# A change to a kernel

A Trainium2 kernel in raw Bass. Each change is traced through the code before it is run; then its result is given, and at the end why.

## The inputs

From the reference program:

~~~python
kernel_name = 'mk_decoder_postln_d1_seqx_r8_a140e9'
~~~

The reference program's inputs, by name, type and shape:

~~~text
x: float32 [32, 100, 128]
ctx_1024: float32 [32, 1444, 128]
L0_attn_W_r: float32 [128, 128]
L0_attn_b_r: float32 [128]
L0_attn_W_k: float32 [128, 128]
L0_attn_b_k: float32 [128]
L0_attn_W_v: float32 [128, 128]
L0_attn_b_v: float32 [128]
L0_attn_W_g: float32 [128, 128]
L0_attn_b_g: float32 [128]
L0_attn_W_o: float32 [128, 128]
L0_attn_b_o: float32 [128]
L0_attn_decay: float32 [16, 1, 1]
L0_attn_eta: float32 [16, 1, 1]
L0_attn_time_mix_r: float32 [1, 1, 128]
L0_attn_time_mix_k: float32 [1, 1, 128]
L0_attn_time_mix_v: float32 [1, 1, 128]
L0_attn_time_mix_g: float32 [1, 1, 128]
L0_attn_gn_weight: float32 [128]
L0_attn_gn_bias: float32 [128]
L0_xattn_Wq: float32 [128, 128]
L0_xattn_bq: float32 [128]
L0_xattn_Wk: float32 [128, 128]
L0_xattn_bk: float32 [128]
L0_xattn_Wv: float32 [128, 128]
L0_xattn_bv: float32 [128]
L0_xattn_Wo: float32 [128, 128]
L0_xattn_bo: float32 [128]
L0_ffn_gate_w: float32 [8, 128]
L0_ffn_gate_b: float32 [8]
L0_ffn_w1: float32 [8, 128, 128]
L0_ffn_b1: float32 [8, 128]
L0_ffn_w2: float32 [8, 128, 128]
L0_ffn_b2: float32 [8, 128]
L0_ffn_w3: float32 [8, 128, 128]
L0_ffn_b3: float32 [8, 128]
~~~

## The kernel

This version passes the check below. Parts that the changes do not touch are left out, as marked.

~~~python
from contextlib import ExitStack
import concourse.bass as bass
from concourse import mybir
F32 = mybir.dt.float32
BF16 = mybir.dt.bfloat16
I32 = mybir.dt.int32
U32 = mybir.dt.uint32
ALU = mybir.AluOpType
ACT = mybir.ActivationFunctionType
AX = mybir.AxisListType
RMAX = bass.bass_isa.ReduceOp.max
B, T, C = 32, 100, 128
H, D = 16, 8
S = 1444
E = 8
G = 4
NG = B // G
GT = G * T
# ... lines 19 to 38 left out
UNITS = tuple(u for lo, hi in SPANS for u in (*((w, c) for c in range(lo, hi) for w in (1, 2)),
                                              *((0, c) for c in range(lo, hi))))
FIRST = tuple(3 * lo for lo, _ in SPANS)
KV_UP_TO = tuple(3 * lo + 2 * (hi - lo) for lo, hi in SPANS)
ROWS = tuple((CW * lo, min(CW * hi, T)) for lo, hi in SPANS)
# ... lines 44 to 56 left out
def span_of(t):
    return next(k for k, (_, hi) in enumerate(ROWS) if t < hi)
# ... lines 59 to 83 left out
NI = NG * E
def prepared_at(n):
    return E * (n - 1) - E // 2 if n > 1 else -3
BANKS = 7
# ... lines 88 to 91 left out
assert RING_LEN % BANKS == 0
LENT = (T_OUT,)
X2T_AT, LOGITS_AT, CWT_AT = 2, 4, 10
LENT_LAST = (X2T_AT, LOGITS_AT, T_OUT, CWT_AT)
# ... lines 96 to 100 left out
def exps_of(t, lent=LENT):
    first = entry(t, 0, lent) % BANKS
# ... lines 103 to 105 left out
def tables(lent):
    exps = tuple((t, lo, hi) for t in range(KT) for lo, hi in exps_of(t, lent))
    freed = {entry(t, g, lent): k + 1 for k, (t, lo, hi) in enumerate(exps) for g in range(lo, hi)}
    return exps, freed, {t: k + 1 for k, (t, _, _) in enumerate(exps)}
EXPS, FREED_BY, EXPS_TO = tables(LENT)
EXPS_LAST, FREED_BY_LAST, EXPS_TO_LAST = tables(LENT_LAST)
NX = len(EXPS)
OUT_ENTRY = lent_entry(T_OUT)
def rows_of(t):
    return LAST if t == KT - 1 else 128
def build(nc, xT, xT_b, ctxT, Wrkvg, mix, WoT, vec_c, bias_t, dec_in, eta_in,
          Wq, Wk, Wv, Wxo, gate_wT, gate_b, dec_all_in, headsel_in, mask_in, w1, w2, w3, b12, b3, ident_in, iota_in, out):
    with ExitStack() as ctx:
        def sb(name, shape, dt=F32):
            return ctx.enter_context(nc.sbuf_tensor(name, shape, dt))
        def sem(name):
# ... lines 122 to 128 stand in the diff
        mixc_s = sb("mixc_s", [C, 4])
        wo_s = sb("wo_s", [C, C])
        wog = sb("wog", [C, C])
        vecc = sb("vecc", [C, 10])
        bo2 = sb("bo2", [C, 1])
        bias_s = sb("bias_s", [T, C])
        dec = sb("dec", [128, Q4])
        root_eta = sb("root_eta", [128, Q4])
        wq_s = sb("wq_s", [C, C])
        wk_s = sb("wk_s", [C, C])
        wv_s = sb("wv_s", [C, C])
# ... lines 140 to 157 left out
        def view(off, n, dt=F32, rows=128):
            v = arena[0:rows, off:off + n]
            if dt != F32:
                v = v.bitcast(dt)
            return v
        at = [0]
        def carve(n):
            o = at[0]
            at[0] += n
            assert at[0] <= ARENA, at[0]
            return o
        def per_batch(v):
            return v.rearrange("p (b n) -> p b n", b=G)
        rkv = view(carve((T + 1) * 96), (T + 1) * 96).rearrange("p (t n) -> p t n", n=96)
        over_wkv = at[0]
        wkv = view(carve((T + 1) * 32), (T + 1) * 32).rearrange("p (t n) -> p t n", n=32)
        state = [view(carve(256), 256) for _ in range(2)]
        rprod = view(carve(256), 256)
        small = view(carve(128), 128)
        stage2 = at[0]
        gT = xo[:, 0:T * B]
        x2in = xo[0:T, :].rearrange("p (b n) -> p b n", b=B)
        at[0] = stage2
        ctx_s = [view(carve(S), S) for _ in range(2)]
        kbuf = [view(carve(S), S) for _ in range(2)]
        vbuf = [view(carve(KT * H * VW), KT * H * VW).rearrange("p (k h n) -> p k h n", k=KT, h=H) for _ in range(2)]
        dk = view(carve((T + 1) * 32), (T + 1) * 32).rearrange("p (t n) -> p t n", n=32)
        kk = view(carve(T * Q4), T * Q4).rearrange("p (t h) -> p t h", h=Q4)
        over_kT = at[0]
        kT = [view(carve(S), S) for _ in range(2)]
        vst = [view(carve(KT * H * VW), KT * H * VW).rearrange("p (k n) -> p k n", k=KT) for _ in range(2)]
        qT = view(carve(B * T), B * T)
        qbd = [view(carve(Q4 * T), Q4 * T).rearrange("p (j t) -> p j t", j=Q4) for _ in range(2)]
        at[0] += 576
        xTt = view(carve((T + 1) * B), (T + 1) * B)
        xb = xTt[:, 0:B * T]
        over_ctx = at[0]
        ctx_s.append(view(carve(S), S))
        at[0] = over_ctx
# ... lines 197 to 206 left out
        at[0] = over_kT
# ... lines 208 to 210 left out
        ev = [view(carve(CW * 32), CW * 32) for _ in range(NEV)]
        assert at[0] <= over_kT + 2 * S + 2 * KT * H * VW
        at[0] = over_kT + 2 * S + 2 * KT * H * VW
        ring = at[0]
        prod = [view(carve(320), 320).rearrange("p (h i j) -> p h i j", h=4, i=D) for _ in range(RING)]
# ... lines 216 to 225 left out
        at[0] = 0
        wkvT = view(carve(T * B), T * B)
        og = [view(carve(GT), GT) for _ in range(2)]
        x1T = [view(carve(GT), GT) for _ in range(2)]
        bst = view(carve(64), 64)
        bns1 = [view(carve(32), 32) for _ in range(2)]
        assert at[0] <= over_wkv
        at[0] = 0
        dif = [view(carve(UC), UC) for _ in range(2)]
        rmax = view(carve(2 * UC), 2 * UC)
        amax = view(carve(2 * UC), 2 * UC)
        assert at[0] <= over_wkv
        pexp = [view(carve(2 * UC), 2 * UC) for _ in range(NP // 2)]
        bvb = xo[:, 3400:3400 + T]
        wexp = [view(carve(E * C), E * C).rearrange("p (e n) -> p e n", e=E) for _ in range(3)]
        b12_s = view(carve(2 * E), 2 * E).rearrange("p (l e) -> p l e", l=2)
# ... lines 242 to 256 stand in the diff
        consts_in = sem("consts_in")
        experts_in = sem("experts_in")
        mixed_w = sem("mixed_w")
        xT_in = [sem(f"xT_in{i}") for i in range(4)]
        proj_done = sem("proj_done")
        evacuated = sem("evacuated")
        turned = sem("turned")
        sig_done = sem("sig_done")
        kv_squared = sem("kv_squared")
        norm2_ready = sem("norm2_ready")
# ... lines 267 to 333 left out
        g_posted = sem("g_posted")
        g_taken = sem("g_taken")
        g_chain = sem("g_chain")
        acc_copied = sem("acc_copied")
        kbound_ready = sem("kbound_ready")
        flag_ready = sem("flag_ready")
        x2_ready = sem("x2_ready")
        x2T_posted = sem("x2T_posted")
        x2T_ready = sem("x2T_ready")
        logits_posted = sem("logits_posted")
# ... lines 344 to 351 stand in the diff
        h1_posted = sem("h1_posted")
        h1_ready = sem("h1_ready")
        h2_posted = sem("h2_posted")
        h2_ready = sem("h2_ready")
        h3_posted = sem("h3_posted")
        h2_scaled = sem("h2_scaled")
        yT_ready = sem("yT_ready")
        y_posted = sem("y_posted")
        shift3 = sem("shift3")
        out_stored = [sem(f"out_stored{i}") for i in range(2)]
# ... lines 362 to 367 left out
        def scale_v(lo, hi):
            return nrm[:, 8 * lo:8 * hi].rearrange("p (t h) -> p t h", h=8)[:, :, Q4:].unsqueeze(3).broadcast_to(
                [128, hi - lo, Q4, D])
# ... lines 371 to 377 left out
            def link(ins):
                n[0] += 1
                ins.then_inc(sm, 1)
                eng.wait_ge(sm, base + n[0])
# ... lines 382 to 384 left out
        def _(sp):
# ... lines 386 to 389 left out
            for i, (lo, hi) in enumerate(XPARTS):
                sp.dma_start(xTt[:, 32 * (lo + 1):32 * (hi + 1)], xT[:, 32 * lo:32 * hi]).then_inc(xT_in[i], 16)
# ... lines 392 to 394 left out
            for dst, src in ((ident, ident_in), (iota, iota_in), (wo_s, WoT), (bias_s, bias_t),
# ... lines 396 to 425 left out
            sp.wait_ge(qabs_ready, NG)
# ... lines 427 to 430 left out
            def next_k(b, u):
                sp.wait_ge(scored, NS * (b + 1))
                sp.wait_ge(kbound_ready, b + 1)
                passed(sp)
                load_k(b + 2, u)
            def next_v(b, u):
                sp.wait_ge(pv_done, NU * (b + 1))
                passed(sp)
                load_v(b + 2, u)
            with sp.Fori(0, B // 2 - 1) as i:
# ... lines 441 to 456 stand in the diff
            with sp.If(redo):
                sp.wait_ge(pv_done, NU * B)
                with sp.Fori(0, B) as b:
                    sp.wait_ge(g_taken, b + 1)
                    passed(sp)
# ... lines 462 to 472 stand in the diff
                    spread_weights(g + 2)
                sp.wait_ge(out_ready, g + 1)
                sp.dma_start(out[g * G:(g + 1) * G].rearrange("b t n -> t b n"), fin[g % 2][:, :, :]
                             ).then_inc(out_stored[g % 2], 16)
            for u in range(2):
                sp.wait_ge(out_stored[u], 16 * (NG // 2))
        @block.tensor
        def _(pe):
            def keep_busy(n):
                for _ in range(n):
# ... lines 483 to 533 left out
            def output_projection(g, u):
                if g >= 2:
                    pe.wait_ge(og_ready, g - 1)
                nc.tensor.matmul(ps[:, u, 0:GT], wog[:], wkvT.rearrange("p (t b) -> p b t", b=B)[:, g * G:(g + 1) * G, :],
                                 start=True, stop=True
                                 ).then_inc(o_posted, 1)
            def tokens_first(g, u):
# ... lines 541 to 543 left out
                for b in range(G):
                    last = nc.tensor.transpose(ps[0:T, 2 + u, b * C:(b + 1) * C], og[u][:, b * T:(b + 1) * T], ident[:])
                last.then_inc(x1p_posted, 1)
            def channels_first(g, u):
# ... lines 548 to 550 left out
                for b in range(G):
                    last = nc.tensor.transpose(ps[:, 4 + u, b * T:(b + 1) * T], x1[:, g * G + b, :], ident[0:T, 0:T])
                last.then_inc(x1T_posted, 1)
            def q_projection(g, u):
# ... lines 555 to 557 left out
                nc.tensor.matmul(ps[:, 6, 0:GT], wq_s[:], x1T[u][:, :], start=True, stop=True).then_inc(q_posted, 1)
# ... lines 559 to 562 left out
            for k in range(NG + 3):
                if k >= 3:
                    channels_first(k - 3, (k - 3) % 2)
                if k < NG:
                    output_projection(k, k % 2)
                if 1 <= k <= NG:
# ... lines 569 to 571 left out
            def cross_out(bank):
                return nc.tensor.matmul(ps[0:T, bank, 0:C], attnT[:, 0:T], wxo_s[:], start=True, stop=True)
            def score(u, t, g, bank):
                m, lo = rows_of(t), 32 * g
                return nc.tensor.matmul(ps[0:m, bank, 0:4 * T], kT[u][lo:lo + 32, t * 128:t * 128 + m],
                                        qbd[u][lo:lo + 32, :, :], start=True, stop=True)
# ... lines 578 to 600 left out
                for n in (2 * t, 2 * t + 1):
                    pv_unit(u, n).then_inc(pv_done, 1)
            def post_out(b, bank):
                pe.wait_ge(quotients_ready, b + 1)
                cross_out(bank).then_inc(out_posted, 1)
            def turn_tokens(g, bank):
                for b in range(G):
                    last = nc.tensor.transpose(ps[:, bank, b * T:(b + 1) * T], x2[g % 2][:, b, :], ident[0:T, 0:T])
                return last
            def gate_logits(g, bank):
                for b in range(G):
# ... lines 612 to 633 stand in the diff
                p = e - BANKS
                if p >= 0:
                    if p == lent_entry(T_OUT, lent):
                        if not first:
                            pe.wait_ge(out_taken, b)
                    elif final and p == lent_entry(X2T_AT, lent):
                        pe.wait_ge(x2T_ready, 1)
                    elif final and p == lent_entry(LOGITS_AT, lent):
                        pe.wait_ge(logits_ready, 1)
                        pe.wait_ge(bound_taken, 1)
                    else:
# ... lines 645 to 647 left out
            def attention(b, u):
# ... lines 649 to 653 left out
                for t in range(KT):
                    if first and t == 1:
                        pe.wait_ge(q_ready, NG)
                    for g in range(4):
# ... lines 658 to 660 left out
                        score(u, t, g, entry(t, g, lent) % BANKS).then_inc(scored, 1)
# ... lines 662 to 668 left out
                    if t == T_OUT and not first:
                        bank_free(b, e)
                        post_out(b - 1, e % BANKS)
                    if t == X2T_AT:
                        bank_free(b, e)
                        transposed(0, e % BANKS)
                    if t == LOGITS_AT:
                        bank_free(b, e)
                        pe.wait_ge(kbound_ready, B)
                        nc.tensor.matmul(ps[0:H, e % BANKS, 128:128 + B], headsel[:], kbound[:, :], start=True, stop=True
                                         ).then_inc(bound_posted, 1)
                        logits(0, e % BANKS)
                    if t == CWT_AT:
                        bank_free(b, e)
# ... lines 683 to 689 stand in the diff
            with nc.Fori(1, B // 2 - 1, engines=[pe.engine], hint_back_edge=True) as i:
                attention(2 * i, 0)
                attention(2 * i + 1, 1)
            attention(B - 2, 0)
            attention(B - 1, 1)
            for t in (KT - 2, KT - 1):
                pv_tile(B - 1, 1, t)
            pe.wait_ge(flag_ready, 1)
            redo = pe.value_load(flags[0:1, 1:2], min_val=0, max_val=1)
            with pe.If(redo):
                with pe.Fori(0, B) as b:
# ... lines 701 to 713 left out
                                pe.wait_ge(g_dif, NU * b + n - SS + 1)
                            passed(pe)
                            scores(0, n).then_inc(g_score2, 1)
                        if n >= SS:
                            pe.wait_ge(g_exp, NU * b + n - SS + 1)
                            passed(pe)
                            pv_unit(0, n - SS).then_inc(g_pv, 1)
                    pe.wait_ge(g_quot, b + 1)
                    passed(pe)
                    cross_out(6).then_inc(g_posted, 1)
                pe.wait_ge(again, 3)
# ... lines 725 to 733 stand in the diff
                if i >= 2:
                    pe.wait_ge(h1_ready, i - 1)
                nc.tensor.matmul(ps[:, 2 + i % 2, 0:GT], wexp[0][:, i % E, :], x2T[i // E % 3][:, :], start=True,
# ... lines 737 to 744 stand in the diff
                                 stop=True).then_inc(h2_posted, 1)
            def layer3(i):
# ... lines 747 to 753 stand in the diff
                        pe.wait_ge(out_ready, g - 1)
                    passed(pe)
                    nc.tensor.matmul(y, b3_s[:, :], cwT[g % 2][:, :], start=True, stop=False)
                pe.wait_ge(h2_scaled, i + 1)
                nc.tensor.matmul(y, wexp[2][:, e, :], h2[i % 3][:, :], start=False, stop=(e == E - 1)
                                 ).then_inc(h3_posted, 1)
            def tokens_last(g):
                pe.wait_ge(yT_ready, g + 1)
                for b in range(G):
                    last = nc.tensor.transpose(ps[0:T, 6 + g % 2, b * C:(b + 1) * C], yT[g % 2][:, b * T:(b + 1) * T],
                                               ident[:])
                last.then_inc(y_posted, 1)
            pe.wait_ge(experts_in, 16 * 5)
            for i in range(NI + 3):
                if i < NI:
                    layer1(i)
                if i == 1:
                    post_out(B - 1, ACC)
                if 1 <= i <= NI:
# ... lines 773 to 782 stand in the diff
                        transposed(n)
                    if at == 5:
                        logits(n)
                if i >= E + 4 and i % E == 4:
                    tokens_last(i // E - 1)
            tokens_last(NG - 1)
        @block.scalar
        def _(act):
            def evacuate(i, w, c, after=True):
                t0, n = CHUNKS[c]
                act.wait_ge(proj_done, i + 1)
# ... lines 794 to 805 left out
            def square(k, after):
                lo, hi = ROWS[k]
# ... lines 808 to 812 left out
                nc.scalar.activation(sq[:, 0:64 * (hi - lo)].rearrange("p (t n) -> p t n", n=64),
                                     rkv[:, lo:hi, 32:96], ACT.Square).then_inc(kv_squared, 1)
            def root(k):
                lo, hi = ROWS[k]
                act.wait_ge(norm2_ready, k + 1)
                nc.scalar.activation(nrm[:, 8 * lo:8 * hi], nrm[:, 8 * lo:8 * hi], ACT.Sqrt).then_inc(norm_ready, 1)
# ... lines 819 to 893 left out
            def x1T_copy(g, u):
# ... lines 895 to 897 left out
                nc.scalar.activation(x1T[u][:, :], ps[:, 4 + u, 0:GT], ACT.Copy).then_inc(x1T_ready, 1)
# ... lines 899 to 903 left out
            def x1_norm(g, u):
# ... lines 905 to 909 left out
                for b in range(G):
                    last = nc.scalar.activation(x1[:, g * G + b, :], ps[0:T, 2 + u, b * C:(b + 1) * C], ACT.Identity,
# ... lines 912 to 914 left out
            def q_copy(g):
                act.wait_ge(q_posted, g + 1)
                nc.scalar.activation(qT[:, g * GT:(g + 1) * GT], ps[:, 6, 0:GT], ACT.Identity, bias=vecc[:, 0:1]
                                     ).then_inc(q_ready, 1)
            for k in range(NG + 4):
                if k >= 4:
                    q_copy(k - 4)
                if 2 <= k < NG + 2:
                    x1_std(k - 2)
                if 3 <= k < NG + 3:
                    x1T_copy(k - 3, (k - 3) % 2)
                if 2 <= k < NG + 2:
# ... lines 927 to 931 left out
            def exp_of(g):
                return nc.scalar.activation(pr[g % 2][:, :, :], lg[:, :, :], ACT.Exp)
            def std(o, done):
                act.wait_ge(var3, done)
                root_of(o).then_inc(std3, 1)
            def gate_exps(g):
                act.wait_ge(logits_ready, g + 1)
                exp_of(g).then_inc(gate_exp, 1)
            def exps(b):
                first, final = (isinstance(b, int) and b == k for k in (0, B - 1))
                for t, lo, hi in EXPS_LAST if final else EXPS:
                    m, bank = rows_of(t), entry(t, lo, LENT_LAST if final else LENT) % BANKS
                    if lo == 0 and not (first and t < 3):
                        act.wait_ge(pv_done, NU * b + 2 * (t - 3) + 2)
                    act.wait_ge(scored, NS * b + 4 * t + hi)
                    nc.scalar.activation(pexp[t % 3][0:m, 4 * T * lo:4 * T * hi].rearrange("p (a n) -> p a n", a=hi - lo),
                                         ps[0:m, bank:bank + hi - lo, 0:4 * T], ACT.Exp,
# ... lines 949 to 964 left out
            with act.If(redo):
                with act.Fori(0, B) as b:
                    for n in range(NU):
                        m = rows_of(n // 2)
                        act.wait_ge(g_dif, NU * b + n + 1)
                        if n >= NP:
                            act.wait_ge(g_pv, NU * b + n - NP + 1)
                        nc.scalar.activation(pexp[n // 2 % 3][0:m, n % 2 * UC:(n % 2 + 1) * UC], dif[n % 2][0:m, :], ACT.Exp,
                                             scale=float(D) ** -0.5).then_inc(g_exp, 1)
                act.wait_ge(again, 1)
                root_of(PRE)
# ... lines 976 to 982 stand in the diff
                    act.wait_ge(h2_posted, i - 1)
                nc.scalar.activation(h1[i % 2][:, :], ps[:, 2 + i % 2, 0:GT], ACT.Relu, bias=b12_s[:, 0, i % E:i % E + 1]
                                     ).then_inc(h1_ready, 1)
            def relu2(i):
                act.wait_ge(h2_posted, i + 1)
                if i >= 3:
                    act.wait_ge(h3_posted, i - 2)
                nc.scalar.activation(h2[i % 3][:, :], ps[:, 4 + i % 2, 0:GT], ACT.Relu, bias=b12_s[:, 1, i % E:i % E + 1]
                                     ).then_inc(h2_ready, 1)
            def write_out(g):
# ... lines 993 to 995 left out
                for b in range(G):
                    last = nc.scalar.activation(fin[g % 2][:, b, :], ps[0:T, 6 + g % 2, b * C:(b + 1) * C], ACT.Identity,
# ... lines 998 to 1001 left out
            for i in range(NI + 1):
# ... lines 1003 to 1006 left out
                for n in range(1, NG):
                    at = i - prepared_at(n)
                    if at == 1 and n > 1:
                        stats_done += 1
                        std(PRE, stats_done)
                    if at == 6:
# ... lines 1013 to 1019 left out
            write_out(NG - 1)
        @block.gpsimd
        def _(pool):
# ... lines 1023 to 1029 left out
            with pool.Else():
                for t in range(1, T + 1):
# ... lines 1032 to 1035 left out
                    nc.gpsimd.tensor_tensor(
                        rprods[t % 2].rearrange("p (h i j) -> p h i j", h=4, i=D),
                        state[t % 2].rearrange("p (h i j) -> p h i j", h=4, i=D),
                        rkv[:, t - 1, 0:32].rearrange("p (h d) -> p h d", d=D).unsqueeze(2).broadcast_to(
# ... lines 1040 to 1044 left out
                    nc.gpsimd.tensor_tensor(half[:, (t - 1) % HALVES, :, :], rp[:, :, 0:D // 2], rp[:, :, D // 2:D],
                                            ALU.add).then_inc(half_ready, 1)
            pool.wait_ge(xb_in, 16)
            for g in range(NG):
                pool.wait_ge(og_ready, g + 1)
                nc.gpsimd.tensor_tensor(og[g % 2][:, :], og[g % 2][:, :], xb[:, g * GT:(g + 1) * GT], ALU.add
# ... lines 1051 to 1061 left out
        def _(dve):
# ... lines 1063 to 1075 left out
            link(V.tensor_scalar(mixc_s[:], mix_s[:], -1.0, 1.0, ALU.mult, ALU.add))
            V.tensor_tensor(w_now[:, :, :], wrkvg[:, :, :], mix_s[:].unsqueeze(2).broadcast_to([C, 4, C]),
                            ALU.mult).then_inc(mixed_w, 1)
            V.tensor_tensor(w_prev[:, :, :], wrkvg[:, :, :], mixc_s[:].unsqueeze(2).broadcast_to([C, 4, C]),
# ... lines 1080 to 1085 left out
            def sum_squares(k):
                lo, hi = ROWS[k]
                dve.wait_ge(kv_squared, k + 1)
                V.tensor_reduce(nrm[:, 8 * lo:8 * hi], sq[:, 0:64 * (hi - lo)].rearrange("p (t d) -> p t d", d=D),
                                AX.X, ALU.add).then_inc(norm2_ready, 1)
            def norm(link, k, general):
                lo, hi = ROWS[k]
                n = hi - lo
                dve.wait_ge(norm_ready, k + 1)
                nv = nrm[:, 8 * lo:8 * hi]
# ... lines 1096 to 1100 left out
                if general:
                    link(V.tensor_tensor(nv2, nv2, root_eta[:].unsqueeze(1).broadcast_to([128, 2 * n, Q4]), ALU.mult))
                else:
                    eta4 = root_eta[:].unsqueeze(1).broadcast_to([128, n, Q4])
# ... lines 1105 to 1107 left out
                link(V.tensor_tensor(f, nv8[:, :, 0:Q4], pw[:, lo:hi, :], ALU.mult))
                link(V.tensor_tensor(nv8[:, :, 0:Q4], nv8[:, :, 0:Q4], pwi[:, lo + 1:hi + 1, :], ALU.mult))
                dve.wait_ge(turned, KV_UP_TO[k])
                link(V.tensor_tensor(dk[:, lo:hi, :].rearrange("p t (h d) -> p t h d", d=D),
                                     rkv[:, lo:hi, 32:64].rearrange("p t (h d) -> p t h d", d=D),
                                     f.unsqueeze(3).broadcast_to([128, n, Q4, D]), ALU.mult))
                m = 8 if general else Q4
                kv = rkv[:, lo:hi, 32:32 + D * m].rearrange("p t (h d) -> p t h d", d=D)
                V.tensor_tensor(kv, kv, nv8[:, :, 0:m].unsqueeze(3).broadcast_to([128, n, m, D]), ALU.mult).then_inc(normed, 1)
            def neighbours(link, k):
# ... lines 1118 to 1122 left out
                V.tensor_reduce(kk[:, a:b, :], tmp.rearrange("p t (h d) -> p t h d", d=D), AX.X, ALU.add
                                ).then_inc(kk_done, 1)
            dve.wait_ge(early_in, 16 * 4)
            V.tensor_copy(bvb, vecc[:, 9:10].broadcast_to([C, T])).then_inc(bv_spread, 1)
# ... lines 1127 to 1130 left out
            link(V.tensor_scalar(clip_test[:, 2, :], clip_test[:, 1, :], -1.0, 1.0, ALU.mult, ALU.add))
# ... lines 1132 to 1135 left out
            link(V.tensor_scalar(clip_test[:, 2, :], hd, -DEC_MIN, None, ALU.add))
# ... lines 1137 to 1141 left out
            link(V.tensor_scalar(dec_eff[:], dec[:], -1.0, clip_test[:, 1, 0:1], ALU.add, ALU.mult))
            link(V.tensor_scalar(pw[:, 1, :], dec_eff[:], 1.0, None, ALU.add))
            m = 1
            while m < T:
                w = min(m, T - m)
                link(V.tensor_tensor(pw[:, m + 1:m + 1 + w, :], pw[:, 1:1 + w, :],
                                     pw[:, m:m + 1, :].broadcast_to([128, w, Q4]), ALU.mult))
# ... lines 1149 to 1156 left out
            def over_i(v):
                return v.unsqueeze(2).broadcast_to([128, 4, D, D])
            def over_j(v):
                return v.unsqueeze(3).broadcast_to([128, 4, D, D])
            def head(v):
                return v.unsqueeze(2).broadcast_to([128, 4, D * D])
# ... lines 1163 to 1168 left out
            with dve.If(may_clip):
# ... lines 1170 to 1185 left out
                with dve.Fori(0, T) as t:
                    link, n = chained(dve, recur, t * N_STEP + 1)
                    link(V.tensor_tensor(pr4, st4[0], over_i(vec_of(rkv, t, 32)), ALU.mult))
                    link(V.tensor_reduce(pred, pr4, AX.X, ALU.add))
# ... lines 1190 to 1194 left out
                    link(V.tensor_reduce(small[:, 4:8], upd.rearrange("p (h n) -> p h n", h=4), AX.X, ALU.add))
# ... lines 1196 to 1201 left out
                    link(V.tensor_reduce(vec_of(wkv, t + 1, 0), pr4, AX.X, ALU.add))
                    assert n[0] == N_STEP, n
            with dve.Else():
# ... lines 1205 to 1207 left out
                def read_out(t):
                    dve.wait_ge(half_ready, t)
                    r = (t - 2) % HALVES
                    V.tensor_reduce(wkv[:, t - 1:t + 1, :], half[:, r:r + 2, :, :], AX.X, ALU.add).then_inc(read_done, 1)
                def scale_r(k):
                    lo, hi = ROWS[k]
                    dve.wait_ge(turned, FIRST[k] + 3 * (SPANS[k][1] - SPANS[k][0]))
                    r4 = rkv[:, lo:hi, 0:32].rearrange("p t (h d) -> p t h d", d=D)
                    V.tensor_tensor(r4, r4, pw[:, lo + 1:hi + 1, :].unsqueeze(3).broadcast_to([128, hi - lo, Q4, D]),
# ... lines 1217 to 1222 left out
                def at(tile, t, o):
                    return tile[:, t, o:o + 32].rearrange("p (h d) -> p h d", d=D)
                def step(t):
                    u, p, base = t % 2, prod[t % RING], STEPS * t + 2
                    dve.wait_ge(recur, base - 1)
                    V.tensor_tensor(p[:, :, :, 0:D], st4[u], over_i(at(dk, t + 1, 0)), ALU.mult).then_inc(recur, 1)
# ... lines 1229 to 1231 left out
                    V.tensor_tensor(up4, over_j(err), over_i(at(rkv, t, 32)), ALU.mult).then_inc(recur, 1)
                    V.scalar_tensor_tensor(p[:, :, :, D + 1], err, -1.0, kk[:, t, :].unsqueeze(2).broadcast_to(
# ... lines 1234 to 1240 left out
                    V.tensor_reduce(err, p[:, :, :, :], AX.X, ALU.add).then_inc(recur, 1)
                    if t > 1 and t % 2:
                        read_out(t - 1)
                def turns(lo, hi):
                    for i in range(lo, hi):
# ... lines 1246 to 1257 left out
                V.tensor_tensor(err, at(rkv, 0, 64), scale_v(0, 1).rearrange("p o h d -> p (o h) d"), ALU.mult).then_inc(recur, 1)
# ... lines 1259 to 1286 left out
            link(V.tensor_tensor(bo2[:], ps[:, 7, 0:1], vecc[:, 8:9], ALU.add))
            link(V.tensor_tensor(bias_s[:], ps[0:T, 7, 128:128 + C], bias_s[:], ALU.add))
# ... lines 1289 to 1313 left out
            def gated(g, u):
# ... lines 1315 to 1317 left out
                V.scalar_tensor_tensor(og[u][:, :], ps[:, u, 0:GT], bo2[:], gT[:, g * GT:(g + 1) * GT],
                                       ALU.add, ALU.mult).then_inc(og_ready, 1)
            def x1_stats(link, g, u):
                dve.wait_ge(x1p_posted, g + 1)
                o = 32 * u
                for b in range(G):
                    last = V.bn_stats(bns1[u][0:T, 6 * b:6 * b + 6], ps[0:T, 2 + u, b * C:(b + 1) * C])
                link(last)
                for b in range(G):
# ... lines 1327 to 1334 left out
            def q_max(g):
                dve.wait_ge(q_ready, g + 1)
                V.tensor_reduce(qabs[:, g * G:(g + 1) * G], qT[:, g * GT:(g + 1) * GT].rearrange(
                    "p (b t) -> p b t", b=G), AX.X, ALU.max, apply_absolute_value=True).then_inc(qabs_ready, 1)
            link, n = chained(dve, chain, base2)
            def spread_q(b, u):
                return V.tensor_tensor(qbd[u][:, :, :], qT[:, bass.ds(b * T, T)].unsqueeze(1).broadcast_to([C, Q4, T]),
                                       headmask[:].unsqueeze(2).broadcast_to([C, Q4, T]), ALU.mult)
            for k in range(NG + 4):
                if 2 <= k < NG + 2:
# ... lines 1345 to 1347 left out
                if k < NG:
                    gated(k, k % 2)
                if 1 <= k <= NG:
                    x1_stats(link, k - 1, (k - 1) % 2)
                if k == NG:
# ... lines 1353 to 1369 left out
            def quotients(link):
# ... lines 1371 to 1373 left out
                for e in range(2):
# ... lines 1375 to 1377 left out
                    last = V.tensor_tensor(dst, src, den.unsqueeze(3).broadcast_to([128, 2, 4, D]), ALU.mult)
                link(last)
                return V.transpose(attnT.rearrange("p (q n) -> p q n", n=32), attn.rearrange("p q a d -> p q (a d)"))
            def take_out(b, bank):
                return V.tensor_tensor(x2in[:, bass.ds(b, 1), :].rearrange("p o n -> p (o n)"), ps[0:T, bank, 0:C],
                                       x1[:, bass.ds(b, 1), :].rearrange("p o n -> p (o n)"), ALU.add)
            n_b = 5
            def add_bias(b, link):
                xb = x1[:, bass.ds(b, 1), :].rearrange("p o n -> p (o n)")
                link(V.tensor_tensor(xb, xb, bias_s[:], ALU.add))
            link3, n3 = chained(dve, ch3, 0)
            started = [0]
            def stats(link, src, o):
                for b in range(G):
                    last = V.bn_stats(sm3[:, o + 6 * b:o + 6 * b + 6], src(b))
                link(last)
                for b in range(G):
# ... lines 1395 to 1400 left out
            def wide(v, n):
                return v.unsqueeze(2).broadcast_to([T, G, n])
            std_of = {}
            def tokens(g):
                return lambda b: x2in[:, g * G + b, :]
            def stats_at(g):
                return POST if g == 1 else PRE
            def normalised(link, g):
                o = stats_at(g)
                link(V.reciprocal(sm3[:, o + 48:o + 52], sm3[:, o + 40:o + 44]))
                for b in range(G):
                    last = V.tensor_scalar(x2[g % 2][:, b, :], tokens(g)(b), sm3[:, o + 32 + 2 * b:o + 33 + 2 * b],
                                           sm3[:, o + 48 + b:o + 49 + b], ALU.subtract, ALU.mult)
                return last
            def tokens_out(g, bank):
                return V.tensor_copy(x2T[g % 3][:, :], ps[:, bank, 0:GT])
            def shifted(link, bank):
                link(V.tensor_tensor(lg[:, :, :], ps[0:T, bank, 0:G * E].rearrange("p (b e) -> p b e", b=G),
                                     gb_s[:].unsqueeze(1).broadcast_to([T, G, E]), ALU.add))
                link(V.tensor_reduce(sm3[:, 56:60], lg[:, :, :], AX.X, ALU.max))
                return V.tensor_tensor(lg[:, :, :], lg[:, :, :], wide(sm3[:, 56:60], E), ALU.subtract)
            def chosen(link, g):
                u = g % 2
                link(V.tensor_reduce(sm3[:, 56:60], pr[u][:, :, :], AX.X, ALU.add))
                link(V.reciprocal(sm3[:, 60:64], sm3[:, 56:60]))
                link(V.tensor_tensor(pr[u][:, :, :], pr[u][:, :, :], wide(sm3[:, 60:64], E), ALU.mult))
                for b in range(G):
                    last = V.max(top[:, b, :], pr[u][:, b, :])
                link(last)
                for b in range(G):
                    last = V.max_index(topi[:, b, :], top[:, b, :], pr[u][:, b, :])
                link(last)
                link(V.tensor_copy(topf[:, :, :], topi[:, :, :]))
            def weighted(link, g):
                u = g % 2
                iob = iota[0:T, :].unsqueeze(1).broadcast_to([T, G, E])
                for k, dst in enumerate((cw[u], oh)):
                    last = V.tensor_tensor(dst[:, :, :], topf[:, :, k:k + 1].broadcast_to([T, G, E]), iob, ALU.is_equal)
                link(last)
                for k, dst in enumerate((cw[u], oh)):
# ... lines 1441 to 1449 stand in the diff
                dve.wait_ge(std3, std_of[PRE, g])
                if g >= 2:
                    dve.wait_ge(x2T_posted, g - 1)
                normalised(link3, g).then_inc(x2_ready, 1)
            def copy_x2T(g, bank=0):
                dve.wait_ge(x2T_posted, g + 1)
                if g >= 3:
                    dve.wait_ge(yT_ready, g - 2)
                tokens_out(g, bank).then_inc(x2T_ready, 1)
            def shift_logits(g, bank=1):
                dve.wait_ge(logits_posted, g + 1)
                shifted(link3, bank).then_inc(logits_ready, 1)
            def top_two(g):
                dve.wait_ge(gate_exp, g + 1)
# ... lines 1464 to 1477 stand in the diff
                if not first:
                    dve.wait_ge(pv_done, NU * b)
                    copy_sums().then_inc(acc_copied, 1)
                if not final:
                    score_bound(b + 1, 1 - u, base)
                    if not first:
                        dve.wait_ge(scored, NS * b)
                    spread_q(b + 1, 1 - u).then_inc(qbd_ready, 1)
                if not first:
                    add_bias(b - 1, link)
                    dve.wait_ge(acc_copied, b)
                    quotients(link).then_inc(quotients_ready, 1)
                    if final:
                        copy_x2T(0, lent_entry(X2T_AT, LENT_LAST) % BANKS)
                        bank = lent_entry(LOGITS_AT, LENT_LAST) % BANKS
                        dve.wait_ge(bound_posted, 1)
                        shift_logits(0, bank)
                        V.tensor_reduce(top_bound[:, :], ps[0:H, bank, 128:128 + B], AX.X, ALU.max).then_inc(bound_taken, 1)
                    dve.wait_ge(out_posted, b)
                    take_out(b - 1, lent_entry(T_OUT, LENT_LAST if final else LENT) % BANKS).then_inc(out_taken, 1)
# ... lines 1498 to 1500 left out
            score_bound(0, 0, base2)
            base2 += 1
            attention(0, 0, base2)
            base2 += 1
            attention(1, 1, base2)
            base2 += n_b
            with nc.Fori(1, B // 2 - 1, engines=[dve.engine], hint_back_edge=True) as i:
                attention(2 * i, 0, i * (2 * n_b) + (base2 - 2 * n_b))
                attention(2 * i + 1, 1, i * (2 * n_b) + (base2 - n_b))
            base2 += (B - 4) * n_b
# ... lines 1511 to 1516 stand in the diff
            normalise(1)
            attention(B - 1, 1, base2 - 1)
# ... lines 1519 to 1525 stand in the diff
                            None, ALU.is_gt).then_inc(flag_ready, 1)
            add_bias(B - 1, link)
            dve.wait_ge(flag_ready, 1)
            redo = dve.value_load(flags[0:1, 1:2], min_val=0, max_val=1)
            last_link = link
            with dve.If(redo):
                dve.wait_ge(pv_done, NU * B)
                with dve.Fori(0, B) as b:
                    spread_q(b, 0).then_inc(g_qbd, 1)
                    for n in range(NU):
# ... lines 1536 to 1563 left out
                    take_out(b, 6).then_inc(g_taken, 1)
                    dve.wait_ge(g_taken, b + 2)
                link, n = chained(dve, g_chain, B * 3)
                link(stats(link, tokens(0), PRE))
                stats(link, tokens(1), POST).then_inc(again, 1)
                dve.wait_ge(again, 2)
                link(normalised(link, 0))
                normalised(link, 1).then_inc(again, 1)
                dve.wait_ge(again, 4)
                tokens_out(0, 0).then_inc(again, 1)
                dve.wait_ge(again, 6)
# ... lines 1575 to 1584 stand in the diff
            quotients(last_link).then_inc(quotients_ready, 1)
            dve.wait_ge(out_posted, B)
            take_out(B - 1, ACC).then_inc(out_taken, 1)
            dve.wait_ge(out_taken, B)
            def scale(i):
                g = i // E
# ... lines 1591 to 1597 stand in the diff
                    dve.wait_ge(y_posted, g - 1)
                V.tensor_tensor(yT[g % 2][:, :], ps[:, 6 + g % 2, 0:GT], x2T[g % 3][:, :], ALU.add).then_inc(yT_ready, 1)
            def last_stats(g):
                dve.wait_ge(y_posted, g + 1)
                if g:
                    dve.wait_ge(out_ready, g)
                std_of[POST, g] = counted(stats(link3, lambda b: ps[0:T, 6 + g % 2, b * C:(b + 1) * C], POST))
            def last_shift(g):
                dve.wait_ge(std3, std_of[POST, g])
                link3(V.reciprocal(sm3[:, POST + 48:POST + 52], sm3[:, POST + 40:POST + 44]))
                V.scalar_tensor_tensor(sm3[:, POST + 52:POST + 56],
                                       sm3[:, POST + 32:POST + 40].rearrange("p (b n) -> p b n", n=2)[:, :, 0], -1.0,
                                       sm3[:, POST + 48:POST + 52], ALU.mult, ALU.mult).then_inc(shift3, 1)
            for i in range(NI + 2):
# ... lines 1612 to 1619 stand in the diff
                    at = i - prepared_at(n)
                    if at == 0 and n > 1:
                        first_stats(n)
                    if at == 2 and n > 1:
                        normalise(n)
                    if at == 6:
                        shift_logits(n)
                    if at == 7:
                        top_two(n)
                    if at == 8:
                        gate_weights(n)
# ... lines 1631 to 1636 left out
            add_residual(NG - 1)
            last_stats(NG - 1)
            last_shift(NG - 1)
def kernel(**inputs):
# ... lines 1641 to 1645 left out
    def wide(v, n):
        return np.ascontiguousarray(np.broadcast_to(v, (n,) + v.shape))
# ... lines 1648 to 1676 left out
    args = [nc.dram_tensor(n + "_dram", v.shape, mybir.dt.from_np(v.dtype), kind="ExternalInput").ap()
            for n, v in arrays.items()]
    args.append(nc.dram_tensor("out_dram", (B, T, C), F32, kind="ExternalOutput").ap())
# ... lines 1680 to 1682 left out
~~~

## The check

Each version is built for the chip and then run in the instruction-level simulator with its race detector on. The run must end, and the outputs must be finite and agree with the reference within bounds. A version can fail by a data race, a semaphore race, a deadlock, NaN or inf, wrong values, a read of memory that it has not written, or a refusal by the build. The simulator fills memory that was never written with NaN and refuses most reads of bytes that still belong to an earlier tile.

## Change 1, to the kernel above

~~~diff
--- before.py
+++ after.py
@@ -122,7 +122,7 @@
             return ctx.enter_context(nc.semaphore(name))
         v_d = nc.dram_tensor("v_d", (B, 128, KT * H * VW), F32).ap()
         k_d = nc.dram_tensor("k_d", (B, C, S), F32).ap()
-        cw_d = nc.dram_tensor("cw_d", (NG, E, GT), F32).ap()
+        cw_d = nc.dram_tensor("cw_d", (NG, G * E, T), F32).ap()
         ident = sb("ident", [128, 128])
         iota = sb("iota", [128, E])
         mix_s = sb("mix_s", [C, 4])
@@ -242,15 +242,17 @@
         b3_s = view(carve(C), C, rows=E)
         assert at[0] <= stage2
         at[0] = stage2
-        x2, fin, pr, cw = ([view(carve(G * k), G * k, rows=T).rearrange("p (b n) -> p b n", b=G) for _ in range(2)]
-                           for k in (C, C, E, E))
+        x2, fin, pr = ([view(carve(G * k), G * k, rows=T).rearrange("p (b n) -> p b n", b=G) for _ in range(2)]
+                       for k in (C, C, E))
+        cwf, cwq = ([view(carve(G * E), G * E) for _ in range(2)] for _ in range(2))
+        cw = [x[0:T, :].rearrange("p (b n) -> p b n", b=G) for x in cwf]
         x2T, h2 = ([view(carve(GT), GT) for _ in range(3)] for _ in range(2))
         h1, yT = ([view(carve(GT), GT) for _ in range(2)] for _ in range(2))
         cwT = [view(carve(GT), GT, rows=E) for _ in range(2)]
         lg, top, topf, oh = (view(carve(G * E), G * E, rows=T).rearrange("p (b e) -> p b e", b=G) for _ in range(4))
         topi = view(carve(G * 8), G * 8, rows=T, dt=U32).rearrange("p (b e) -> p b e", b=G)
         sm3 = view(carve(128), 128, rows=T)
-        cwb = [view(carve(E * GT), E * GT).rearrange("p (e n) -> p e n", e=E) for _ in range(2)]
+        cwb = [view(carve(E * GT), E * GT).rearrange("p (b e t) -> p b e t", b=G, e=E) for _ in range(2)]
         ps = ctx.enter_context(nc.psum_tensor("ps", [128, 8, 512], F32))
         idle_set = sem("idle_set")
         wrkvg_in = sem("wrkvg_in")
@@ -344,8 +346,7 @@
         logits_ready = sem("logits_ready")
         gate_exp = sem("gate_exp")
         cw_ready = sem("cw_ready")
-        cwT_posted = sem("cwT_posted")
-        cwT_ready = sem("cwT_ready")
+        cwT_in = sem("cwT_in")
         again = sem("again")
         cw_out = sem("cw_out")
         cwb_in = sem("cwb_in")
@@ -441,16 +442,26 @@
                 for u in range(2):
                     next_k(2 * i + u, u)
                     next_v(2 * i + u, u)
+            def store_weights(g, done):
+                for lo in range(0, T, 32):
+                    n = min(32, T - lo)
+                    sp.dma_start(cw_d[g][:, lo:lo + n], cwq[g % 2][lo:lo + 32, 0:n]).then_inc(done, 16)
             def load_weights(g):
-                return sp.dma_start(cwb[g % 2].rearrange("p e n -> p (e n)"),
-                                    cw_d[g:g + 1].rearrange("o e n -> o (e n)").broadcast_to([128, E * GT]))
+                return sp.dma_start(cwb[g % 2].rearrange("p b e t -> p (b e t)"),
+                                    cw_d[g:g + 1].rearrange("o n t -> o (n t)").broadcast_to([128, E * GT]))
+            def load_turned(g):
+                return sp.dma_start(cwT[g % 2].rearrange("e (b t) -> e b t", b=G),
+                                    cw_d[g].rearrange("(b e) t -> e b t", e=E))
             def spread_weights(g):
-                sp.wait_ge(cwT_ready, g + 1)
-                sp.dma_start(cw_d[g], cwT[g % 2][:, :]).then_inc(cw_out, 16)
-                sp.wait_ge(cw_out, 16 * (g + 1))
+                sp.wait_ge(cw_ready, g + 1)
+                store_weights(g, cw_out)
+                sp.wait_ge(cw_out, 64 * (g + 1))
                 if g >= 2:
                     sp.wait_ge(h2_scaled, E * (g - 1))
                 load_weights(g).then_inc(cwb_in, 16)
+                if g >= 2:
+                    sp.wait_ge(h3_posted, E * (g - 2) + 1)
+                load_turned(g).then_inc(cwT_in, 16)
             spread_weights(0)
             sp.wait_ge(flag_ready, 1)
             redo = sp.value_load(flags[0:1, 1:2], min_val=0, max_val=1)
@@ -462,11 +473,13 @@
                     sp.dma_start(kT[0][:, :], k_d[bass.ds(b, 1)].rearrange("o p n -> (o p) n")).then_inc(g_in, 16)
                     sp.dma_start(vst[0].rearrange("p k n -> p (k n)"),
                                  v_d[bass.ds(b, 1)].rearrange("o p n -> (o p) n")).then_inc(g_in, 16)
-                sp.wait_ge(again, 11)
+                sp.wait_ge(again, 9)
                 sp.wait_ge(cwb_in, 16)
-                sp.dma_start(cw_d[0], cwT[0][:, :]).then_inc(again, 16)
-                sp.wait_ge(again, 27)
+                sp.wait_ge(cwT_in, 16)
+                store_weights(0, again)
+                sp.wait_ge(again, 73)
                 load_weights(0).then_inc(again, 16)
+                load_turned(0).then_inc(again, 16)
             spread_weights(1)
             for g in range(NG):
                 if g + 2 < NG:
@@ -612,22 +625,14 @@
                     last = nc.tensor.matmul(ps[0:T, bank, b * E:(b + 1) * E], x2T[g % 3][:, b * T:(b + 1) * T], gw_s[:],
                                             start=True, stop=True)
                 return last
-            def turn_weights(g, bank):
-                for b in range(G):
-                    last = nc.tensor.transpose(ps[0:E, bank, 64 + b * T:64 + (b + 1) * T], cw[g % 2][:, b, :],
-                                               ident[0:T, 0:T])
-                return last
             def transposed(g, bank=0):
                 pe.wait_ge(x2_ready, g + 1)
                 turn_tokens(g, bank).then_inc(x2T_posted, 1)
             def logits(g, bank=1):
                 pe.wait_ge(x2T_ready, g + 1)
                 if g:
-                    pe.wait_ge(cwT_ready, g)
+                    pe.wait_ge(logits_ready, g)
                 gate_logits(g, bank).then_inc(logits_posted, 1)
-            def weights_first(g, bank=1):
-                pe.wait_ge(cw_ready, g + 1)
-                turn_weights(g, bank).then_inc(cwT_posted, 1)
             def bank_free(b, e):
                 first, final = (isinstance(b, int) and b == k for k in (0, B - 1))
                 lent, freed = (LENT_LAST, FREED_BY_LAST) if final else (LENT, FREED_BY)
@@ -683,7 +688,6 @@
                         pe.wait_ge(bound_taken, 1)
                         nc.tensor.transpose(ps[0:1, e % BANKS, 0:H], top_bound[:, :], ident[0:H, 0:H]
                                             ).then_inc(bound_posted, 1)
-                        weights_first(0, e % BANKS)
             pe.wait_ge(acc_cleared, 2)
             attention(0, 0)
             attention(1, 1)
@@ -725,9 +729,7 @@
                 turn_tokens(0, 0).then_inc(again, 1)
                 pe.wait_ge(again, 5)
                 gate_logits(0, 1).then_inc(again, 1)
-                pe.wait_ge(again, 9)
-                turn_weights(0, 1).then_inc(again, 1)
-                pe.wait_ge(again, 11)
+                pe.wait_ge(again, 105)
             def layer1(i):
                 if i % E == 0:
                     pe.wait_ge(x2T_ready, i // E + 1)
@@ -737,8 +739,6 @@
                                  stop=True).then_inc(h1_posted, 1)
             def layer2(i):
                 pe.wait_ge(h1_ready, i + 1)
-                if i == 0:
-                    pe.wait_ge(cwT_ready, 1)
                 if i >= 2:
                     pe.wait_ge(h2_ready, i - 1)
                 nc.tensor.matmul(ps[:, 4 + i % 2, 0:GT], wexp[1][:, i % E, :], h1[i % 2][:, :], start=True,
@@ -747,7 +747,7 @@
                 g, e = i // E, i % E
                 y = ps[:, 6 + g % 2, 0:GT]
                 if e == 0:
-                    pe.wait_ge(cwT_ready, g + 1)
+                    pe.wait_ge(cwT_in, 16 * (g + 1))
                     if g == 1:
                         pe.wait_ge(out_taken, B)
                     if g >= 2:
@@ -773,10 +773,6 @@
                     layer2(i - 1)
                 if i >= 3:
                     layer3(i - 3)
-                for n in range(1, NG):
-                    at = i - prepared_at(n)
-                    if at == 8:
-                        weights_first(n)
                 for n in range(1, NG):
                     at = i - prepared_at(n)
                     if at == 3:
@@ -976,7 +972,7 @@
                 root_of(POST).then_inc(again, 1)
                 act.wait_ge(again, 7)
                 exp_of(0).then_inc(again, 1)
-                act.wait_ge(again, 11)
+                act.wait_ge(again, 9)
             def relu1(i):
                 act.wait_ge(h1_posted, i + 1)
                 if i >= 2:
@@ -1441,9 +1437,8 @@
                     last = V.tensor_tensor(dst[:, :, :], dst[:, :, :], pr[u][:, :, k:k + 1].broadcast_to([T, G, E]),
                                            ALU.mult)
                 link(last)
-                return V.tensor_tensor(cw[u][:, :, :], cw[u][:, :, :], oh[:, :, :], ALU.add)
-            def weights_out(g, bank):
-                return V.tensor_copy(cwT[g % 2][:, :], ps[0:E, bank, 64:64 + GT])
+                link(V.tensor_tensor(cw[u][:, :, :], cw[u][:, :, :], oh[:, :, :], ALU.add))
+                return V.transpose(cwq[u][:, :], cwf[u][:, :])
             def first_stats(g):
                 std_of[PRE, g] = counted(stats(link3, tokens(g), stats_at(g)))
             def normalise(g):
@@ -1464,14 +1459,8 @@
                 chosen(link3, g)
             def gate_weights(g):
                 if g >= 2:
-                    dve.wait_ge(cwT_posted, g - 1)
+                    dve.wait_ge(cw_out, 64 * (g - 1))
                 weighted(link3, g).then_inc(cw_ready, 1)
-            def copy_cwT(g, bank=1):
-                dve.wait_ge(cwT_posted, g + 1)
-                if g >= 2:
-                    dve.wait_ge(cw_out, 16 * (g - 1))
-                    dve.wait_ge(h3_posted, E * (g - 2) + 1)
-                weights_out(g, bank).then_inc(cwT_ready, 1)
             def attention(b, u, base):
                 first, final = (isinstance(b, int) and b == k for k in (0, B - 1))
                 link, n = chained(dve, chain, base + 1)
@@ -1511,6 +1500,8 @@
             attention(B - 2, 0, base2)
             base2 += n_b
             dve.wait_ge(out_taken, B - 2)
+            for x in cwf:
+                link3(V.memset(x[96:128, :], 0.0))
             first_stats(0)
             first_stats(1)
             normalise(0)
@@ -1519,7 +1510,6 @@
             base2 += n_b - 1
             bank = lent_entry(CWT_AT, LENT_LAST) % BANKS
             dve.wait_ge(bound_posted, 2)
-            copy_cwT(0, bank)
             link, n = chained(dve, chain, base2)
             link(V.tensor_reduce(clip_test[0:1, 0, 0:1], ps[0:1, bank, 0:H], AX.X, ALU.max))
             V.tensor_scalar(flags[0:1, 1:2], clip_test[0:1, 0, 0:1], SCORE_BOUND * float(D) ** 0.5,
@@ -1575,10 +1565,9 @@
                 shifted(link, 1).then_inc(again, 1)
                 dve.wait_ge(again, 8)
                 chosen(link, 0)
+                dve.wait_ge(cw_out, 64)
                 weighted(link, 0).then_inc(again, 1)
-                dve.wait_ge(again, 10)
-                weights_out(0, 1).then_inc(again, 1)
-                dve.wait_ge(again, 43)
+                dve.wait_ge(again, 105)
             dve.wait_ge(pv_done, NU * B)
             copy_sums().then_inc(acc_copied, 1)
             dve.wait_ge(acc_copied, B)
@@ -1591,7 +1580,8 @@
                 dve.wait_ge(h2_ready, i + 1)
                 if i % E == 0:
                     dve.wait_ge(cwb_in, 16 * (g + 1))
-                V.tensor_tensor(h2[i % 3][:, :], h2[i % 3][:, :], cwb[g % 2][:, i % E, :], ALU.mult).then_inc(h2_scaled, 1)
+                h = h2[i % 3].rearrange("p (b t) -> p b t", b=G)
+                V.tensor_tensor(h, h, cwb[g % 2][:, :, i % E, :], ALU.mult).then_inc(h2_scaled, 1)
             def add_residual(g):
                 dve.wait_ge(h3_posted, E * (g + 1))
                 if g >= 2:
@@ -1612,8 +1602,6 @@
                 for n in range(1, NG):
                     if i - prepared_at(n) == 4:
                         copy_x2T(n)
-                    if i - prepared_at(n) == 9:
-                        copy_cwT(n)
                 if i >= 2:
                     scale(i - 2)
                 for n in range(1, NG):
~~~

### Trace

1. The diff in order.
 - `cw_d` becomes (8, 32, 100).
 - `cw` becomes rows 0:100 of the new 128-row `cwf`; `cwq` is new (4 × 32 columns in all with `cwf`); `cwb` is viewed as (b e t).
 - `cwT_posted` and `cwT_ready` give way to `cwT_in`.
 - SP gains `store_weights` (four DMAs), `load_turned` and new waits; the redo branch uses `again` 9, 73, 105.
 - PE loses `turn_weights`, `weights_first` and their waits; `logits` waits `logits_ready`; `layer3` waits `cwT_in`.
 - ACT's redo wait becomes 9.
 - DVE gains two memsets and `V.transpose` and loses `copy_cwT`; `scale` indexes `cwb` differently.

2. Layout. A 32×32 block transpose gives `cwq[32q+n, j] = cwf[32q+j, n]`, with n = 8b+e. `store_weights` runs lo = 0, 32, 64, 96 with n = 32, 32, 32, 4 and sends `cwq[lo:lo+32, 0:n]` to columns lo onwards, so `cw_d[g][8b+e, t]` is the weight of token t. `load_weights` reads 3200 elements as (b e t). `load_turned` reads (b e) t as e b t into an 8-row tile, with partitions in dim 0. `scale` multiplies two [128, 4, 100] operands. The values agree.

3. Are rows 100..127 of `cwf` ever read unwritten? `link3(V.memset(x[96:128, :], 0.0))` fills rows 96..127 of both tiles before `first_stats(0)`, and rows 96..99 are later overwritten by `weighted`. The sum into `cw` is wrapped in `link` before `V.transpose`, as the Trainium skill's Vector page demands for a same-engine read after write. All 128 source rows exist.

4. Space. The arena grows by 64 columns there. At offsets 2112..2239 from `stage2` the new tiles lie over `ctx_s[1]`, which was consumed before attention. `cwb[1]` moves 64 columns, but its first load needs `cw_ready` 2, after all scores.

5. Removed PE waits. `layer2(0)` lost `cwT_ready` 1. Does a DVE read of the lent bank remain open? DVE reads `ps[0:1, bank, 0:H]` and then posts `flag_ready`; PE has `pe.wait_ge(flag_ready, 1)` before any layer. In bank 1, `logits(g)` now waits `logits_ready` g; the increment is on the last instruction of `shifted`, after the linked PSUM read. No other reader of bank 1 remains, so no bank conflict is found.

6. Redo counts. Stats 1, roots 2, normalised 3, turned 4, copied 5, logits 6, shifted 7, exponent 8, weighted 9. Four stores bring 73, two loads 105. DVE's `cw_out` 64 protects the first `cwq[0]`, and SP waits `cwb_in` 16 and `cwT_in` 16 before overwriting `cw_d[0]`. The counts meet.

7. Buffer reuse. `gate_weights(2)` waits `cw_out` 64, so `cwq[0]` has been read; `gate_weights(7)` waits 384, the store of group 5. SP waits all 64 increments of one group before the next group's stores. `load_turned(2)` waits `h3_posted` 1; the increment is on the matmul after `nc.tensor.matmul(y, b3_s[:, :], cwT[g % 2][:, :]` and matmuls complete in order, so `cwT[0]` is free.

8. Deadlock. SP runs spread 0, spread 1, then spread g+2 ahead of output g. `load_turned(2)` needs `h3_posted` 1 and PE's `layer3(0)` needs only `cwT_in` 16. For spread 7, SP first needs `out_ready` 5; group 4's output is due long before `gate_weights(7)` at DVE trip 52. No cycle shows.

9. Several DMAs share `cwb_in` and `cwT_in`. The Trainium skill's DMA page says that completion is not FIFO per issuing engine, and that two DMAs in flight on one semaphore can satisfy a wait before the earlier one has landed. For `cwb_in`: `load_weights(g+1)` needs `cw_ready` g+2, from `gate_weights(g+1)` at DVE trip 8g+4 for g ≥ 1. DVE's own wait for 16(g+1) is in `scale(8g)` at trip 8g+2. That wait comes first on the same engine, so the load follows it.

10. The same question for `cwT_in`, whose waiter is PE. For g = 0: `layer3(0)` waits 16 at PE trip 3; `load_turned(1)` needs `gate_weights(1)`, DVE trip 5, after `scale(3)`. That needs `relu2(3)`, which waits `h3_posted` 1, so `layer3(0)` is done. The first trip is ordered.

11. For g = 1: `layer3(8)` waits `cwT_in` 32 at PE trip 11, after `layer2(10)` in that trip. `prepared_at(2)` is 4, so `gate_weights(2)` comes at DVE trip 12, behind `scale(10)`. That needs `h2_ready` 11, hence `relu2(10)`, which waits `h2_posted` 11 and `h3_posted` 8. Count 8 is `layer3(7)`, one short of `layer3(8)`. With `load_turned(1)` late, PE stands at the wait for 32 while DVE posts `cw_ready` 3. SP stores group 2, passes `h2_scaled` 8 and `h3_posted` 1, and issues `load_turned(2)`, also on `cwT_in`. SP never waits for `load_turned(1)`. Increments of both transfers can then meet `pe.wait_ge(cwT_in, 32)`.

12. Can another edge close it? PE's token work for group 2 is at trips 7 and 9, too early. Formerly `weights_first(2)` stood at PE trip 12, after `layer3(9)`, and SP's trigger `cwT_ready` followed it; that link is gone. `last_stats(0)` waits `y_posted` 1, from PE trip 12, and would close the gap if DVE ran it before trip 12's `gate_weights`. Its call is in the omitted lines after that trip's `gate_weights(n)` call; only a call at the end of trip 11 or earlier would help. The printed lines give no such order.

13. Middle and last. For g = 4: `layer3(32)` waits 80 at PE trip 35; `gate_weights(5)` at DVE trip 36 follows `scale(34)`, which proves `h3_posted` 32 only. For g = 6: the wait for 112 against `load_turned(7)` has the same one-step gap. For g = 7 no later load exists.

14. Weighing. Layout, initialisation, counts and buffer reuse hold. The open fault is `cwT_in`: from group 1 on, the next turned load may increment it while PE's wait for the current one is pending. Stale `cwT` data would be its consequence, but the ambiguous wait is met first. The likeliest report is a semaphore race; the doubt is the omitted placement of `last_stats` and that the overlap needs a slow DMA.

Verdict before the run: it fails with a semaphore race (chance of passing: 36 in 100).

### Result

The version failed with a semaphore race.

~~~text
SemaphoreRace: SP (I-399) increments semaphore 203:cwT_in from 32 to 48 and is not ordered after PE (I-3382)'s wait for it >= 32, which can be met by SP (I-389) (incremented it to 32) and also by this update: on hardware the wait may pass after either.
~~~

## Trying a fix

Step 11 found it: I-399 is `load_turned(2)`, raising `cwT_in` from 32 to 48; I-389 is `load_turned(1)`; I-3382 is `layer3(8)`'s wait. A repair can order each turned load after its predecessor's increment; one SP wait in `spread_weights` covers step 13's groups too.

~~~diff
--- before.py
+++ after.py
@@ -462,4 +462,6 @@
                 if g >= 2:
                     sp.wait_ge(h3_posted, E * (g - 2) + 1)
+                if g:
+                    sp.wait_ge(cwT_in, 16 * g)
                 load_turned(g).then_inc(cwT_in, 16)
             spread_weights(0)
~~~

SP now counts all of `load_turned(g - 1)` before it issues `load_turned(g)`, so the later increments follow those that PE's wait counted. That is safe even if PE has not yet passed its wait. SP waits only for its own issued load, so no deadlock cycle is added, and no count or space changes. `cwb_in` keeps its order by step 9. The remaining risk is a fault hidden behind this one, such as in an omitted bank wait. Chance of passing: 86 in 100.

The patched version passed the check.

The run confirms that SP's wait for `16 * g` removes the race and adds no deadlock in the simulator; the patched version was not run on a chip. The patch cures the fault. It gives up the overlap of consecutive turned loads, and SP stands at that wait before its later work. Another place would be the `h3_posted` wait: a count of `E * (g - 1) + 1` for g ≥ 1 would order each load after PE's previous wait.

## Why change 1 failed

For a wait for at least a count, an uncounted increment is safe when ordered after the wait or after the increments it counted. The Trainium skill's DMA page gives the hazard: transfers in flight on one semaphore can fill each other's count. Before the change, PE's program order and `cwT_ready` protected these lines. A chip could pass with `cwT[1]` incomplete if its load is slow enough (not run).

The trace in hindsight. Step 11 decided it, and its gap of one `h3_posted` count holds in the printed code. Recounted: `gate_weights(2)` falls at DVE trip 4 + 8 = 12, `layer3(8)` at PE trip 11, and the redo counts reach 9, 73 and 105. Step 8's "only" is not exact: `layer3(0)` also waits `h2_scaled` 1, which needs `cwb_in` 16 from the first spread and adds no cycle. Step 12 left the place of `last_stats` to omitted lines; the result settles that nothing there orders the pair. Step 9's clearance of `cwb_in` agrees with the patched version, which passes with that semaphore's waits unchanged. Step 10's clearance of the first trip agrees with the message, which names group 1's wait. Step 13's later groups were not reported on their own; the same repair covers them.

To carry over. When a change replaces a compute engine's ready signal with a DMA's completion on one counting semaphore, check for each trip that the next DMA's increments are ordered after the consumer's wait for the previous one, or after the increments which that wait counts, and list the orderings that the removed instructions supplied.
